# A change to a kernel

A Trainium2 kernel in Tile. Each change is traced through the code before it is run; then its result is given, and at the end why.

## The inputs

The reference program's inputs, by name, type and shape:

~~~text
x: float32 [2708, 128]
adj: float32 [2708, 2708]
L0_gnn_W: float32 [128, 128]
L0_gnn_b: float32 [128]
L1_gnn_Wq: float32 [1024, 128]
L1_gnn_Wk: float32 [1024, 128]
L1_gnn_Wv: float32 [1024, 128]
L1_gnn_Wo: float32 [128, 1024]
L2_gnn_W_n: float32 [128, 128]
L2_gnn_b_n: float32 [128]
L2_gnn_W_c: float32 [128, 128]
L2_gnn_b_c: float32 [128]
L2_gnn_gamma: float32 [128]
L2_gnn_beta: float32 [128]
L3_gnn_weight: float32 [128, 128]
L3_gnn_bias: float32 [128]
L3_gnn_w1: float32 [128, 256]
L3_gnn_b1: float32 [128]
~~~

## The kernel

This version passes the check below. Parts that the changes do not touch are left out, as marked.

~~~python
from contextlib import ExitStack
from itertools import chain
import concourse.bass as bass
import concourse.tile as tile
from concourse import mybir
from concourse.masks import make_identity
from concourse._compat import with_exitstack
FP = mybir.dt.float32
AF = mybir.ActivationFunctionType
ALU = mybir.AluOpType
AX = mybir.AxisListType
PSUM = bass.MemoryType.PSUM
DRAM = bass.MemoryType.DRAM
P = 128
BF = mybir.dt.bfloat16
BK = 512
HEAD = 8
GRP = 4
SLOT = 32
KS = 16
SEG = 5
CAND = 8 * SEG
ROOM = (16, 9, 8, 7, 7, 7, 6, 6, 6, 5, 5, 5, 5, 4, 4, 4, 4, 3, 3, 3, 2, 2)
STAY = 8
I32 = mybir.dt.int32
U32 = mybir.dt.uint32
MOST = 2.0**15
# ... lines 28 to 34 stand in the diff
def gnn4_kernel(
    ctx: ExitStack,
    tc: tile.TileContext,
    x: bass.AP,
    adj: bass.AP,
    w0: bass.AP,
    b0: bass.AP,
    wq: bass.AP,
# ... lines 43 to 56 left out
):
    nc = tc.nc
    N, C = x.shape
    assert C == P
    HD = wq.shape[0]
    assert HD == C * HEAD
    KC = HD // P
    NG = C // GRP
    rows = _cuts(N, P)
    NT = len(rows)
    NF = N // P
    REM = N - NF * P
    cols = _cuts(N, BK)
    NC = len(cols)
    assert NC <= 6
    assert NT == len(ROOM)
    EPS = 1e-5
    const = ctx.enter_context(tc.tile_pool(name="const", bufs=1))
    keep = ctx.enter_context(tc.tile_pool(name="keep", bufs=1))
    dram = ctx.enter_context(tc.tile_pool(name="dram", bufs=1, space=DRAM))
    ident = const.tile([P, P], FP, name="ident")
    make_identity(nc, ident)
    ones = const.tile([P, P], FP, name="ones")
    nc.gpsimd.memset(ones, 1.0)
    eps = const.tile([P, 1], FP, name="eps")
    nc.gpsimd.memset(eps, EPS)
    x_sb = keep.tile([P, NT, C], FP, name="x_sb")
    deg = keep.tile([P, NT], FP, name="deg")
    nc.gpsimd.memset(deg, 1.0)
    REC = 2 * KS + 1
    rec = keep.tile([P, NT, REC], I32, name="rec")
# ... lines 88 to 90 left out
    for t, (r0, _) in enumerate(rows):
        nc.gpsimd.iota(rec[:, t, 2 * KS :], pattern=[[0, 1]], base=r0, channel_multiplier=1)
    srt = keep.tile([P, NT, REC], I32, name="srt")
# ... lines 94 to 97 left out
    full = keep.tile([P, 1], FP, name="full")
    below = keep.tile([P, 2 * NT], FP, name="below")
    nc.gpsimd.memset(below, 0.0)
    ovf = keep.tile([1, 1], I32, name="ovf")
    few = keep.tile([P, 1], FP, name="few")
    flag = keep.tile([1, 2], I32, name="flag")
    seg_w = -(-N // SEG)
    segs = [(c0, min(seg_w, N - c0)) for c0 in range(0, N, seg_w)]
    assert len(segs) == SEG
    eighth = keep.tile([P, SEG], FP, name="eighth")
    nc.gpsimd.memset(eighth, 0.0)
    def neighbours(t, sz, a, pool, seg0, at48):
        cv = pool.tile([P, 2, CAND], FP, name="n_cv")
        ci = pool.tile([P, CAND], I32, name="n_ci")
        for i, (c0, w) in enumerate(segs):
            nc.vector.max(cv[:sz, 0, 8 * i : 8 * i + 8], a[:sz, c0 : c0 + w])
        yield
        for i, (c0, w) in enumerate(segs):
# ... lines 116 to 119 left out
        for i in range(0, KS, 8):
            v = nval[:sz, t, i : i + 8]
            src = cv[:sz, i // 8]
            nc.vector.max(v, src)
            nc.vector.max_index(pos[:sz, i : i + 8].bitcast(U32), v, src)
            if i + 8 < KS:
                nc.vector.match_replace(cv[:sz, 1], v, src, 0.0)
# ... lines 127 to 200 left out
        for t, (_, sz) in enumerate(rows):
# ... lines 202 to 207 left out
        for t, (_, sz) in enumerate(rows):
# ... lines 209 to 213 left out
        for t0, tw in _cuts(NT, 4):
# ... lines 215 to 227 left out
    with ExitStack() as ph:
        lp = ph.enter_context(tc.tile_pool(name="l0", bufs=1))
# ... lines 230 to 232 left out
        tp = ph.enter_context(tc.tile_pool(name="l0_adjT", bufs=STAY))
        ps = ph.enter_context(tc.tile_pool(name="l0_ps", bufs=3, space=PSUM))
        pm = ph.enter_context(tc.tile_pool(name="l0_pm", bufs=2, space=PSUM))
# ... lines 236 to 255 left out
        def turned(t, a, both):
            sz = rows[t][1]
            at = tp.tile([P, NT, P], FP, name="a_tr")
# ... lines 259 to 277 left out
        with tc.manual_schedule():
# ... lines 279 to 316 left out
            for t0, tw in _cuts(NT, 4):
                hg = hp.tile([P, 4, C], FP, name="h_1", bufs=2)
                part = [(t - t0, rows[t][1]) for t in range(t0, t0 + tw)]
# ... lines 320 to 442 left out
            def product(t):
                sz = rows[t][1]
                at = there.pop(t)
# ... lines 446 to 459 left out
            def positive(t):
                at = there.pop(t)
# ... lines 462 to 503 left out
    VW = HEAD + 1
    QKV = 3 * HEAD + 1
    q_at, k_at, v_at = (slice(i * HEAD, (i + 1) * HEAD) for i in range(3))
# ... lines 507 to 510 left out
    more_n = dram.tile([NT * P, C, VW], FP, name="more_n")
    o_g = dram.tile([NG, P, GRP * NT * VW], FP, name="o_g")
    WHOLE = N // NT
    LEFT = N - WHOLE * NT
    assert WHOLE < P and 0 < LEFT < NT
# ... lines 516 to 522 left out
    def store_group(eng, g, src):
        flat = o_d[g * GRP * N : (g + 1) * GRP * N].rearrange("(i n) k -> i n k", n=N)
        even = WHOLE // 16 * 16
        for p0, p1, nt in ((0, even, NT), (even, WHOLE, NT), (WHOLE, WHOLE + 1, LEFT)):
            eng.dma_start(
                flat[:, p0 * NT : p0 * NT + (p1 - p0) * nt].rearrange(
                    "i (p t) k -> p i (t k)", t=nt
                ),
                src[p0:p1, :, :nt].rearrange("p i t k -> p i (t k)"),
            )
    def store_nodes(eng, dst, src):
        eng.dma_start(dst.rearrange("(p t) k -> p t k", t=NT), src)
    top = keep.tile([P, 4], FP, name="top")
    most2 = keep.tile([P, 2, C], FP, name="most2")
    x1_d = dram.tile([N, C], FP, name="x1_d")
    store_rows(nc.sync, x1_d, x_sb)
    def in_order(pool, ps):
        B = KS + 1
# ... lines 541 to 543 left out
        nc.vector.reduce_sum(cnt, on, axis=AX.X)
# ... lines 545 to 554 left out
        nc.vector.tensor_tensor(
            is_in, is_in, cnt[:, None].to_broadcast([P, B, NT]), ALU.is_equal
# ... lines 557 to 559 left out
        W = B * NT
        pt = ps.tile([P, BK], FP, name="s_tot", tag="tr")
        nc.tensor.matmul(pt[:, :W], ones, flat_in, start=True, stop=True)
        acc = [pool.tile([P, W], FP, name=f"s_acc{i}") for i in range(2)]
        nc.vector.memset(acc[0][:, :1], 0.0)
        nc.vector.tensor_copy(acc[0][:, 1:], pt[:, : W - 1])
        pt = ps.tile([P, BK], FP, name="s_pre", tag="tr")
        nc.tensor.matmul(pt[:, :W], up, flat_in, start=True, stop=True)
        pre = pool.tile([P, W], FP, name="s_before")
        nc.vector.tensor_copy(pre, pt[:, :W])
# ... lines 570 to 572 left out
        while w < W:
            nc.vector.tensor_copy(b[:, :w], a[:, :w])
            nc.vector.tensor_tensor(b[:, w:], a[:, w:], a[:, : W - w], ALU.add)
# ... lines 576 to 578 left out
        nc.vector.tensor_tensor(a, a, pre, ALU.add)
        nc.vector.tensor_tensor(a, a, flat_in, ALU.mult)
        place = pool.tile([P, NT], FP, name="s_place")
        nc.vector.reduce_sum(
            place, a.rearrange("p (b t) -> p t b", t=NT), axis=AX.X
        )
        at = pool.tile([P, NT], I32, name="s_at")
        nc.vector.tensor_copy(at, place)
        yield
        for t, (_, sz) in enumerate(rows):
            nc.gpsimd.indirect_dma_start(
                out=list_d,
                out_offset=bass.IndirectOffsetOnAxis(ap=at[:sz, t : t + 1], axis=0),
                in_=rec[:sz, t],
                in_offset=None,
# ... lines 594 to 599 stand in the diff
        op = ph.enter_context(tc.tile_pool(name="l1o", bufs=1))
        ps = ph.enter_context(tc.tile_pool(name="l1p_ps", bufs=2, space=PSUM))
        pm = ph.enter_context(tc.tile_pool(name="l1p_pm", bufs=6, space=PSUM))
        zero = lp.tile([NT * P - N, QKV], FP, name="zero")
        nc.gpsimd.memset(zero, 0.0)
        nc.sync.dma_start(qkv_d[N * P :], zero)
        HALF = C // 2
        with tc.manual_schedule():
            ots = [op.tile([P, C, QKV], FP, name=f"qkv{i}") for i in range(3)]
# ... lines 609 to 617 stand in the diff
                        pq = pm.tile([P, BK], FP, name="qkv_ps", tag="mm")
                        nc.tensor.matmul(
                            pq[:sz],
                            hT[:, r0 : r0 + sz],
                            wT[i][:, c0 * HEAD : (c0 + HALF) * HEAD],
                            start=True,
                            stop=True,
                        )
                        to = ot[:sz, c0 : c0 + HALF, i * HEAD : (i + 1) * HEAD]
                        got_ = pq[:sz].rearrange("p (c h) -> p c h", h=HEAD)
                        n += 1
                        if n % 2:
                            nc.scalar.mul(to, got_, scale)
                        else:
                            nc.vector.tensor_scalar_mul(to, got_, scale)
                            next(sort, None)
# ... lines 634 to 640 left out
    def load_wo(lp, wk_pool, ps, tag):
# ... lines 642 to 644 left out
        for k0, kw in _cuts(KC, 4):
            pt = ps.tile([P, 4, C], FP, name="wo_ps", tag="tr")
            for k in range(kw):
                nc.tensor.transpose(pt[:, k], wo_nat[:, (k0 + k) * P : (k0 + k + 1) * P], ident)
# ... lines 649 to 651 left out
    def project_out(both, turn_bank, sum_bank, woT, t):
        r0, sz = rows[t]
# ... lines 654 to 658 left out
        while turning:
            yield 1
        turning.append(t)
        pt = turn_bank()
        for k in range(KC):
            nc.tensor.transpose(
                pt[:, k // 4, (k % 4) * P : (k % 4) * P + sz],
                nat[:sz, k * P : (k + 1) * P],
                ident[:sz, :sz],
            )
        for j in range(KC // 4):
            nc.scalar.copy(
# ... lines 671 to 676 left out
        while adding:
            yield 1
        adding.append(t)
# ... lines 680 to 684 left out
        yield SOON
        nc.vector.tensor_tensor(x_sb[:sz, t], x_sb[:sz, t], po[:sz], ALU.add)
        yield 1
        adding.remove(t)
    LOAD, SOON = 6, 2
    with ExitStack() as ph:
        lp = ph.enter_context(tc.tile_pool(name="l1_c", bufs=1))
        kp = ph.enter_context(tc.tile_pool(name="l1_k", bufs=2))
# ... lines 693 to 699 stand in the diff
        ps_g = ph.enter_context(tc.tile_pool(name="l1_psg", bufs=2, space=PSUM))
        ps_v = ph.enter_context(tc.tile_pool(name="l1_psv", bufs=1, space=PSUM))
# ... lines 702 to 785 stand in the diff
            for _ in range(8):
                yield
            for e, at in enumerate((q_at, k_at)):
                sq = lp.tile([P, GRP, NT, HEAD], FP, name="sq")
                nc.scalar.activation(sq, raw[:, :, :, at], AF.Square)
                yield
                n2 = sm.tile([P, GRP, NT], FP, name="n2")
                nc.vector.reduce_sum(n2, sq, axis=AX.X)
                nc.vector.tensor_reduce(
# ... lines 795 to 820 stand in the diff
            def load(j):
                raws[j] = big.tile([P, GRP, NT, QKV], FP, name="n_raw", tag="big")
                load_group(nc.sync, raws[j], j)
            for j in range(2):
                load(j)
                yield
            for j in range(NG):
                if j + 2 < NG:
                    load(j + 2)
                raw = raws.pop(j)
# ... lines 831 to 835 left out
                for dst, src in (
                    (kv[:, :, j % 2, :, 0], k_at),
                    (kv[:, :, j % 2, :, 1], v_at),
                    (qn[:, :, j % 2], q_at),
                ):
                    nc.scalar.copy(dst, raw[:, :, :, src].rearrange("p i t k -> p t i k"))
                    yield
                    yield
                if j % 2:
                    hs = slice((j - 1) * GRP, (j + 1) * GRP)
                    store_nodes(
                        nc.sync,
                        kv_n[:, hs].rearrange("n i k -> n (i k)"),
                        kv.rearrange("p t j i e k -> p t (j i e k)"),
                    )
                    store_nodes(
                        nc.sync,
                        q_n[:, hs].rearrange("n i k -> n (i k)"),
# ... lines 854 to 856 left out
        def sorted_rows():
# ... lines 858 to 860 left out
            over = sm.tile([P, NT, KS], FP, name="s_over", bufs=1)
            nc.gpsimd.memset(over, 0.0)
            for t, room in enumerate(ROOM):
# ... lines 864 to 867 left out
            nc.vector.tensor_reduce(
                full, over.rearrange("p t k -> p (t k)"), axis=AX.X, op=ALU.max
# ... lines 870 to 872 left out
        def from_neighbours():
# ... lines 874 to 881 left out
            def load(b):
                t, s0, w = todo[b]
                r0, sz = rows[t]
                if s0 == 0:
                    qs[t] = tm.tile([P, C, HEAD], FP, name="c_q", tag="c_q")
                    nc.gpsimd.indirect_dma_start(
# ... lines 888 to 890 left out
                        in_offset=bass.IndirectOffsetOnAxis(ap=s_row[:sz, t], axis=0),
                    )
                kvs[b] = big.tile([P, S, C, 2, HEAD], FP, name="c_kv", tag="big")
                for e in range(w):
                    nc.gpsimd.indirect_dma_start(
# ... lines 896 to 898 left out
                        in_offset=bass.IndirectOffsetOnAxis(
                            ap=s_nbr[:sz, t, s0 + e : s0 + e + 1], axis=0
                        ),
                    )
            zs, vs = {}, {}
            def logits(b):
# ... lines 905 to 907 left out
                nc.gpsimd.tensor_tensor(zs[b][:sz], kvs[b][:sz, 0, :, 0], qs[t][:sz], ALU.mult)
# ... lines 909 to 922 left out
            def values(b):
                t, s0, w = todo[b]
                sz = rows[t][1]
                c, kv = cs.pop(b)[:sz], kvs.pop(b)
                vs[b] = z = tm.tile([P, 2, BK // HEAD, HEAD], FP, name="c_v", tag="c_v")
                nc.vector.tensor_tensor(
# ... lines 929 to 931 left out
                    .to_broadcast([sz, 2, C // 2, HEAD]),
                    ALU.mult,
                )
                if s0:
                    nc.vector.tensor_tensor(dens[t][:sz], dens[t][:sz], c, ALU.add)
            def added(b):
                t, s0, w = todo[b]
                sz = rows[t][1]
                z = vs.pop(b)
                if s0 == 0:
                    accs[t] = ps_v.tile([P, 2, BK], FP, name="v_ps")
                for j in range(2):
                    nc.tensor.matmul(
                        accs[t][:sz, j],
                        ident[:sz, :sz],
# ... lines 947 to 950 left out
                if s0 + w == ROOM[t]:
                    done.append(t)
            def store():
                while done:
                    t = done.pop()
                    sz = rows[t][1]
                    acc = lp.tile([P, C, VW], FP, name="c_acc", tag="n_kv", bufs=2)
                    nc.scalar.copy(
                        acc[:sz, :, :HEAD],
                        accs.pop(t)[:sz].rearrange("p j (c k) -> p (j c) k", k=HEAD),
                    )
                    nc.scalar.copy(acc[:sz, :, HEAD], dens.pop(t)[:sz])
                    nc.gpsimd.indirect_dma_start(
                        out=more_n.rearrange("n c k -> n (c k)"),
                        out_offset=bass.IndirectOffsetOnAxis(ap=s_row[:sz, t], axis=0),
# ... lines 966 to 969 left out
            if REM:
                none = tm.tile([P, C // 2 * VW], FP, name="none", tag="tmp")
# ... lines 972 to 1002 left out
        def normalise(g, ring):
            last = g == NG - 1
            if ring == "tm":
                co = tm.tile([P, NT, GRP, VW], FP, name="r_more", tag="c_q")
                ro = tm.tile([P, NT, GRP, VW], FP, name="r_raw", tag="tmp")
            else:
                both = big.tile([P, 2, NT, GRP, VW], FP, name="r_both", tag="big")
                ro, co = both[:, 0], both[:, 1]
            if not last:
                nc.sync.dma_start(ro.rearrange("p t i k -> p (t i k)"), o_g[g])
            nc.sync.dma_start(
                co.rearrange("p t i k -> p t (i k)"),
                more_n[:, g * GRP : (g + 1) * GRP].rearrange("(p t) i k -> p t (i k)", t=NT),
            )
            yield LOAD
# ... lines 1018 to 1027 stand in the diff
            yield SOON
            rs = sm.tile([P, NT, GRP], FP, name="r_rs")
            on = co.rearrange("p t i k -> p (t i k)")[:, : GRP * NT * HEAD].rearrange(
                "p (i t k) -> p i t k", i=GRP, t=NT
            )
            nc.vector.reciprocal(rs, ro[:, :, :, HEAD])
            nc.vector.tensor_tensor(
                on.rearrange("p i t k -> p t i k"),
                ro[:, :, :, :HEAD],
                rs[:, :, :, None].to_broadcast([P, NT, GRP, HEAD]),
                ALU.mult,
            )
            yield SOON
            store_group(nc.sync, g, on)
            yield SOON
        woT = load_wo(lp, big, ps_t, "big")
        first = chain(by_node(), sorted_rows(), from_neighbours())
# ... lines 1045 to 1047 left out
        for t, (r0, sz) in enumerate(rows):
            need = min((((r0 + sz) * P - 1) // N) // GRP, NG - 1)
            while done <= need:
                beside.append((done, done, True))
                done += 1
                while late and late[0][1] <= done - 3:
                    beside.append(late.pop(0))
            late.append((t, need, False))
# ... lines 1056 to 1059 left out
        HOLD = 10**6
        def turn_bank():
            return ps_v.tile([P, 2, BK], FP, name="v_ps")
        def sum_bank():
            return ps_c.tile([P, 2, S, C], FP, name="c_c")[:, 0, 0]
        def projected(t, ring):
# ... lines 1066 to 1071 left out
            yield from project_out(both, turn_bank, sum_bank, woT, t)
        def begin(summed):
# ... lines 1074 to 1076 left out
            last = norm and i == NG - 1
# ... lines 1078 to 1081 left out
            for ring in ("tm",) if last else ("tm", "big") if norm else ("cv", "big"):
                if len(rings[ring]) < room[ring]:
                    beside.pop(0)
                    gen = normalise(i, ring) if norm else projected(i, ring)
                    entry = [gen, None, need if norm else NG, True]
                    rings[ring].append(entry)
                    under_way.append(entry)
                    return entry
            return None
        def step(n, summed):
            entry = next((e for e in under_way if e[1] <= n), None)
            if entry is None:
                entry = begin(summed)
            if entry is None:
                return False
            wait = next(entry[0], None)
            if wait is None:
                entry[3] = False
                under_way.remove(entry)
                for ring in rings.values():
                    while ring and not ring[0][3]:
                        ring.pop(0)
            else:
                entry[1] = n + wait
            return True
        def run(gen):
            for _ in gen:
                pass
        mid = NT // 2
# ... lines 1111 to 1117 stand in the diff
            nc.gpsimd.memset(b, 1.0)
        wide = [lp.tile([P, (TM - 1) * VW * B_ALL + P], FP, name=f"y{i}") for i in range(2)]
        mwp = [lp.tile([P, P], FP, name=f"mw{i}") for i in range(2)]
        for b in wide + mwp:
            nc.gpsimd.memset(b, 0.0)
        def mul_v(o, x, y):
            nc.vector.tensor_tensor(o, x, y, ALU.mult)
# ... lines 1125 to 1149 stand in the diff
            )
            nc.scalar.copy(y[:, :T, :, 0], v)
            mul_g(
                y[:, :T, :, 1:],
                bks[d % 2][:, t0:t1, None, 1:B_ALL].to_broadcast([P, T, VW, HEAD]),
# ... lines 1155 to 1181 stand in the diff
                  for a, b in [(x, b1) for x in range(b0, b1, 4)]]
        NCH = len(chunks)
        def turn(d, c):
            h, t0, n = chunks[c]
            pt = ps_t.tile([P, 4, P], FP, name="f_ps", tag="tr")
            for m in range(n):
                nc.tensor.transpose(pt[:, m], fqs[d][:, t0 + m], ident)
            fts[d, c] = ftp.tile([P, 4, P], FP, name="fT")
            nc.scalar.copy(fts[d, c][:, :n], pt[:, :n])
        def evaluate(d, c):
            h, t0, n = chunks[c]
            g, i = d // GRP, d % GRP
            if g not in ros:
                ros[g] = kp.tile([P, NT, GRP, VW], FP, name="o_raw")
            pg = ps_g.tile([P, 4, BK // 4], FP, name="g_ps")
            ft = fts.pop((d, c))
            for m in range(n):
                nc.tensor.matmul(
                    pg[:, m],
                    ft[:, m],
                    mws[d],
# ... lines 1203 to 1205 left out
            z = tm.tile([P, 4, VW, B_ALL], FP, name="z")
            nc.vector.tensor_tensor(
                z[:, :n],
                pg[:, :n, : B_ALL * VW].rearrange("p t (k b) -> p t k b", k=VW),
                bqs[d % 2][:, t0 : t0 + n, None, :B_ALL].to_broadcast([P, n, VW, B_ALL]),
                ALU.mult,
            )
            nc.vector.reduce_sum(
                ros[g][:, t0 : t0 + n, i],
                z[:, :n],
                axis=AX.X,
            )
        def bounds():
            nc.vector.memset(top, 0.0)
            p2 = sm.tile([C, 2], FP, name="p2")
            for e in range(2):
                pt = ps_t.tile([P, BK], FP, name="g_tr", tag="tr")
                nc.tensor.transpose(pt[:C, :P], most2[:, e], ident)
                nc.vector.tensor_reduce(p2[:, e : e + 1], pt[:C, :P], axis=AX.X, op=ALU.max)
                yield
            nc.vector.tensor_tensor(top[:, 0:1], p2[:, 0:1], p2[:, 1:2], ALU.mult)
            nc.vector.tensor_tensor(top[:, 1:2], p2[:, 0:1], p2[:, 1:2], ALU.max)
            yield
            nc.vector.tensor_reduce(top[:, 2:3], nval, axis=AX.XY, op=ALU.max)
            nc.vector.tensor_reduce(top[:, 3:4], nval, axis=AX.XY, op=ALU.min)
            yield
            low = sm.tile([P, 1], FP, name="low")
            nc.vector.tensor_scalar_mul(top[:, 3:4], top[:, 3:4], -1.0)
            nc.vector.tensor_reduce(low, below, axis=AX.X, op=ALU.max)
            nc.vector.tensor_tensor(top[:, 3:4], top[:, 3:4], low, ALU.max)
            nc.vector.tensor_tensor(top[:, 3:4], top[:, 3:4], full, ALU.max)
            nc.vector.tensor_reduce(low, eighth, axis=AX.X, op=ALU.max)
            nc.vector.tensor_tensor(top[:, 3:4], top[:, 3:4], low, ALU.max)
            yield
            pt = ps_t.tile([P, BK], FP, name="g_tr", tag="tr")
            nc.tensor.transpose(pt[:4, :P], top, ident)
            t4 = sm.tile([4, 1], FP, name="top4")
            nc.vector.tensor_reduce(t4, pt[:4, :P], axis=AX.X, op=ALU.max)
            yield
            pt = ps_t.tile([P, BK], FP, name="g_tr", tag="tr")
            nc.tensor.transpose(pt[:1, :4], t4, ident[:4, :4])
            bnd = sm.tile([1, 6], FP, name="bound")
# ... lines 1248 to 1253 left out
            nc.vector.tensor_tensor(bnd[:, 4:5], bnd[:, 4:5], bnd[:, 2:3], ALU.mult)
            nc.vector.tensor_scalar(bnd[:, 1:2], bnd[:, 1:2], MOST**2, None, ALU.is_le)
            nc.vector.tensor_tensor(bnd[:, 4:5], bnd[:, 4:5], bnd[:, 1:2], ALU.mult)
            nc.vector.tensor_scalar(bnd[:, 5:6], bnd[:, 3:4], 0.0, None, ALU.is_le)
            nc.vector.tensor_scalar(ovf, bnd[:, 5:6], -1.0, 1.0, ALU.mult, ALU.add)
            yield
            pt = ps_t.tile([P, BK], FP, name="g_tr", tag="tr")
            nc.tensor.matmul(pt[:, :1], ones[0:1], bnd[:, 5:6], start=True, stop=True)
            nc.vector.tensor_copy(few, pt[:, :1])
            nc.vector.tensor_tensor(bnd[:, 4:5], bnd[:, 4:5], bnd[:, 5:6], ALU.mult)
            nc.vector.tensor_scalar(flag[:, 0:1], bnd[:, 4:5], -1.0, 1.0, ALU.mult, ALU.add)
            nc.vector.tensor_scalar(
                flag[:, 1:2], bnd[:, 4:5], -float(C), float(C), ALU.mult, ALU.add
            )
        limits = bounds()
        with tc.manual_schedule():
# ... lines 1270 to 1281 stand in the diff
                moments(0, h, 0, TM)
                with_values(1, h)
            weighted(0)
            third, half = -(-mid // 3), -(-(NT - mid) // 2)
            at = [(0, a, a + third) for a in range(0, mid, third)]
            at += [(1, a, a + half) for a in range(0, NT - mid, half)]
            assert len(at) < NCH
            for d in range(D):
                asked = queries(d + 1) if d + 1 < D else iter(())
                for c in range(NCH):
                    if d + 2 < D and c == 0:
                        while len(got) <= (d + 2) // GRP:
# ... lines 1294 to 1300 stand in the diff
                    if d + 1 < D and c == len(at):
                        weighted(d + 1)
                    if c + 1 < NCH:
                        turn(d, c + 1)
                    elif d + 1 < D:
                        turn(d + 1, 0)
                    evaluate(d, c)
                    for _ in range(3 if c < 4 else NCH * 3):
                        next(asked, None)
                    if d + 1 < D and c < len(at):
                        moments(d + 1, *at[c])
                    if d + 2 < D and c in (2, NCH - 1):
                        with_values(d + 2, int(c > 2))
                    if soon and next(soon[0], "done") == "done":
                        soon.pop(0)
                    n += 1
                    owed += PACE
                    while owed >= 1 and first is not None:
                        owed -= 1
                        if next(first, "done") == "done":
                            first = None
                    if first is None:
# ... lines 1323 to 1325 left out
                    if d >= D - 3:
                        next(limits, None)
                g = d // GRP
                if d % GRP == GRP - 1 and g < NG - 1:
                    sums(g, ros.pop(g))
                if (d + 2) % GRP == 0 and (d + 2) // GRP + 1 < NG:
                    soon.append(prepare((d + 2) // GRP + 1, got))
# ... lines 1333 to 1336 left out
            while beside or under_way:
                if not step(n, NG):
# ... lines 1339 to 1345 left out
    with ExitStack() as ph:
        lp = ph.enter_context(tc.tile_pool(name="l2", bufs=1))
        wk_pool = ph.enter_context(tc.tile_pool(name="l2w", bufs=2))
        ap = ph.enter_context(tc.tile_pool(name="l2_adj", bufs=4))
        natural = []
        def rows_of_adj2(t):
# ... lines 1352 to 1354 left out
            natural.append(a)
        with tc.tile_pool(name="l2_ps0", bufs=2, space=PSUM) as ps:
# ... lines 1357 to 1366 left out
            nc.vector.tensor_tensor(bias, bias, bc_sb, ALU.add)
# ... lines 1368 to 1373 left out
        with ExitStack() as gh:
# ... lines 1375 to 1381 left out
            with tc.For_i(0, heads) as d:
                nat = []
                for at in (q_at, k_at, slice(2 * HEAD, QKV)):
                    a = gp.tile([P, NT, at.stop - at.start], FP, name=f"g_nat{len(nat)}")
                    load_rows(nc.sync, a, qkv_d[bass.ds(d * N, N), at])
                    nat.append(a)
                q, k, v = nat
                kT = gp.tile([HEAD, N], FP, name="g_kT")
                for t, (r0, sz) in enumerate(rows):
                    pt = g_t.tile([P, BK], FP, name="g_tr", tag="tr")
# ... lines 1392 to 1452 left out
        with tc.tile_pool(name="l2_pa", bufs=1, space=PSUM) as pa:
# ... lines 1454 to 1488 left out
        with tc.tile_pool(name="l3_g4", bufs=NC) as g4, tc.tile_pool(
            name="l3_ln", bufs=2, space=PSUM
        ) as p_ln, tc.tile_pool(name="l3_ab", bufs=2, space=PSUM) as p_ab, tc.manual_schedule():
# ... lines 1492 to 1494 left out
            def column(c):
                c0, cw = cols[c]
                t0 = c0 // P
                part = [(t - t0, rows[t][1]) for t in range(t0, min(t0 + BK // P, NT))]
# ... lines 1499 to 1577 left out
    with ExitStack() as ph:
# ... lines 1579 to 1600 left out
        with tc.tile_pool(name="l3_more", bufs=2) as mp, tc.tile_pool(
            name="l3_once", bufs=1
        ) as m1, tc.tile_pool(name="l3_mps", bufs=1, space=PSUM) as ps:
# ... lines 1604 to 1609 left out
            with tc.For_i(0, nc.values_load(ovf, min_val=0, max_val=1)):
# ... lines 1611 to 1633 left out
                with tc.For_i(0, rounds):
                    for t, (r0, sz) in enumerate(rows):
# ... lines 1636 to 1652 left out
                        row = mp.tile([P, 1], I32, name="row_i")
# ... lines 1654 to 1696 left out
        sm = ph.enter_context(tc.tile_pool(name="l3_sm", bufs=2))
        ps = ph.enter_context(tc.tile_pool(name="l3_ps", bufs=3, space=PSUM))
        pm = ph.enter_context(tc.tile_pool(name="l3_pm", bufs=3, space=PSUM))
        for t, (_, sz) in enumerate(rows):
            row = bass.IndirectOffsetOnAxis(ap=s_row[:sz, t], axis=0)
# ... lines 1702 to 1752 left out
~~~

## The check

Each version is built for the chip and then run in the instruction-level simulator with its race detector on. The run must end, and the outputs must be finite and agree with the reference within bounds. A version can fail by a data race, a semaphore race, a deadlock, NaN or inf, wrong values, a read of memory that it has not written, or a refusal by the build. The simulator fills memory that was never written with NaN and refuses most reads of bytes that still belong to an earlier tile. Tile gives a tile its slot at its first write; tiles of one tag take their slots in the order in which the code first writes them, while other ready work may be reordered; a deadlock over slots is found when the kernel is built.

## Change 1, to the kernel above

~~~diff
--- before.py
+++ after.py
@@ -28,7 +28,9 @@
 MAX_ADJ = 37
 MAX_LOGIT = 0.25
 C1, C2, C3, C4 = 0.99999065, 0.500008, 0.16730228, 0.04159059
-F_ALL, B_ALL = 128, 9
+F_ALL, B_ALL = 85, 9
+LIN, ZZZ, XZ, YYY, XXX = 6, 7, 11, 17, 27
+ZZ, YYZ, ZZX, YY, XXY, XX = 37, 40, 52, 61, 67, 85
 def _cuts(n, w):
     return [(s, min(w, n - s)) for s in range(0, n, w)]
 @with_exitstack
@@ -594,6 +596,83 @@
             )
             if t % 2:
                 yield
+    W = keep.tile([P, B_ALL], FP, name="W")
+    def weights(pool, psum):
+        r = pool.tile([1, 5, F_ALL], FP, name="w_r")
+        one, by_z, by_y, by_x, mult = (r[:, i] for i in range(5))
+        def put(row, v, o, n):
+            nc.gpsimd.memset(row[:, o : o + n], v)
+        put(one, C3, 0, F_ALL)
+        put(one, 1.0, 0, 1)
+        put(one, 0.0, 1, LIN)
+        put(one, 2.0 * C2, XZ, 6)
+        put(one, C2, ZZ, 3)
+        put(one, 3.0 * C3, YYZ, 21)
+        put(one, C2, YY, 6)
+        put(one, 3.0 * C3, XXY, 18)
+        yield
+        put(by_z, C4, 0, F_ALL)
+        put(by_z, C1, 0, 1)
+        put(by_z, 2.0 * C2, 1, 3)
+        put(by_z, 0.0, 4, 3)
+        put(by_z, 0.0, XZ, 6)
+        put(by_z, 4.0 * C4, XXX, 10)
+        put(by_z, 0.0, ZZ, 3)
+        put(by_z, 6.0 * C4, YYZ, 12)
+        put(by_z, 3.0 * C4, ZZX, 9)
+        put(by_z, 0.0, YY, 6)
+        put(by_z, 12.0 * C4, XXY, 18)
+        yield
+        put(by_y, C4, 0, F_ALL)
+        put(by_y, C1, 0, 1)
+        put(by_y, 0.0, 1, 3)
+        put(by_y, C2, 4, 3)
+        put(by_y, 4.0 * C4, ZZZ, 4)
+        put(by_y, 6.0 * C3, XZ, 6)
+        put(by_y, 3.0 * C3, ZZ, 3)
+        put(by_y, 3.0 * C4, YYZ, 12)
+        put(by_y, 12.0 * C4, ZZX, 9)
+        put(by_y, 0.0, YY, 6)
+        put(by_y, 6.0 * C4, XXY, 18)
+        yield
+        put(by_x, C4, 0, F_ALL)
+        put(by_x, C1, 0, 1)
+        put(by_x, C2, 1, LIN)
+        put(by_x, 3.0 * C3, XZ, 6)
+        put(by_x, 4.0 * C4, YYY, 10)
+        put(by_x, 0.0, ZZ, 3)
+        put(by_x, 12.0 * C4, YYZ, 12)
+        put(by_x, 6.0 * C4, ZZX, 9)
+        put(by_x, 3.0 * C3, YY, 6)
+        put(by_x, 3.0 * C4, XXY, 18)
+        yield
+        put(mult, 1.0, 0, F_ALL)
+        for o, n in ((ZZZ, 4), (YYY, 10), (XXX, 10)):
+            put(mult, 3.0, o + 1, 2)
+            if n > 4:
+                put(mult, 3.0, o + 4, 5)
+                put(mult, 6.0, o + 5, 1)
+        yield
+        for o, n, w in ((ZZ, 3, 1), (YY, 6, 1), (YYZ, 6, 2), (ZZX, 3, 3), (XXY, 6, 3)):
+            put(mult, 2.0, o + w, w)
+            if n > 3:
+                put(mult, 2.0, o + 3 * w, 2 * w)
+        yield
+        nc.vector.tensor_tensor(
+            r[:, :4], r[:, :4], r[:, 4:5].to_broadcast([1, 4, F_ALL]), ALU.mult
+        )
+        yield
+        pt = psum.tile([P, BK], FP, name="w_col", tag="mm")
+        for i in range(4):
+            nc.tensor.matmul(
+                pt[:F_ALL, i : i + 1], r[:, i], ones[0:1, 0:1], start=True, stop=True
+            )
+        nc.vector.tensor_copy(W[:F_ALL, 0:1], pt[:F_ALL, 0:1])
+        for i, (b, n) in enumerate(((1, 2), (3, 3), (6, 3))):
+            nc.vector.tensor_copy(
+                W[:F_ALL, b : b + n], pt[:F_ALL, i + 1 : i + 2].to_broadcast([F_ALL, n])
+            )
+        yield
     with ExitStack() as ph:
         lp = ph.enter_context(tc.tile_pool(name="l1p", bufs=1))
         so = ph.enter_context(tc.tile_pool(name="l1p_so", bufs=1))
@@ -609,9 +688,12 @@
             for ot in ots:
                 nc.gpsimd.memset(ot[:, :, 3 * HEAD :], 1.0)
             sort = in_order(so, ps)
+            weigh_rows = weights(lp, pm)
             n = 0
             for t, (r0, sz) in enumerate(rows):
                 ot = ots[t % 3]
+                if t > 2:
+                    next(weigh_rows, None)
                 for i in range(3):
                     scale = (C**-0.5, 1.0, 1.0)[i]
                     for c0 in (0, HALF):
@@ -693,7 +775,6 @@
         big = ph.enter_context(tc.tile_pool(name="l1_big", bufs=3))
         tm = ph.enter_context(tc.tile_pool(name="l1_tm", bufs=2))
         sm = ph.enter_context(tc.tile_pool(name="l1_sm", bufs=2))
-        fp = ph.enter_context(tc.tile_pool(name="l1_f", bufs=2))
         ftp = ph.enter_context(tc.tile_pool(name="l1_ft", bufs=3))
         ps_t = ph.enter_context(tc.tile_pool(name="l1_pst", bufs=1, space=PSUM))
         ps_m = ph.enter_context(tc.tile_pool(name="l1_psm", bufs=1, space=PSUM))
@@ -702,84 +783,43 @@
         ps_q = ph.enter_context(tc.tile_pool(name="l1_psq", bufs=1, space=PSUM))
         ps_c = ph.enter_context(tc.tile_pool(name="l1_psc", bufs=1, space=PSUM))
         cw = lp.tile([P, NT, KS], FP, name="c_w")
-        B_W = 29
-        def features(mul, k, b, f, kp=None, other=None):
+        B_W = B_ALL
+        def features(mul, k, b, f, kp):
             n, T = k.shape[:2]
-            kp = k if kp is None else kp
-            kh = kp.rearrange("p t (h e) -> p t h e", h=2)
-            ks = k.rearrange("p t (h e) -> p t h e", h=2)
-            two, two_s = (a.rearrange("p t (x w) -> p t x w", w=2) for a in (kp, k))
-            inn = b[:, :, 9:21].rearrange("p t (h e) -> p t h e", h=2)
-            crs = b[:, :, 21:29].rearrange("p t (h e) -> p t h e", h=2)
-            mul2, kp2 = (mul, kp) if other is None else other
-            kh2 = kp2.rearrange("p t (h e) -> p t h e", h=2)
-            nc.scalar.copy(b[:, :, 1:9], k)
-            nc.scalar.copy(f[:, :, :8], k)
-            nc.scalar.activation(inn[:, :, :, :4], ks, AF.Square)
-            mul(
-                inn[:, :, :, 4:6],
-                two[:, :, :, 0].rearrange("p t (h x) -> p t h x", h=2),
-                two_s[:, :, :, 1].rearrange("p t (h x) -> p t h x", h=2),
-            )
-            yield
-            for a in range(2):
+            gs = kp.rearrange("p t (g e) -> p t g e", g=3)
+            hs = k.rearrange("p t (g e) -> p t g e", g=3)
+            two = f[:, :, ZZ : ZZ + 3 * (YY - ZZ)].rearrange("p t (g w) -> p t g w", g=3)
+            cub = f[:, :, ZZZ : ZZZ + 3 * (XXX - YYY)].rearrange("p t (g w) -> p t g w", g=3)
+            first, second, third = gs[..., 0:1], gs[..., 1:2], gs[:, :, 0:2, 2:3]
+            nc.scalar.copy(b[:, :, 1:9], k[:, :, :8])
+            nc.scalar.copy(f[:, :, 1 : 1 + LIN], k[:, :, 2:8])
+            mul(two[..., 0:2], first.to_broadcast([n, T, 3, 2]), hs[..., 0:2])
+            yield
+            mul(two[..., 2:3], second, hs[..., 1:2])
+            yield
+            mul(two[:, :, 1:, 3:5], third.to_broadcast([n, T, 2, 2]), hs[:, :, 1:, 0:2])
+            yield
+            mul(two[:, :, 1:, 5:6], third, hs[:, :, 0:2, 2:3])
+            yield
+            mul(cub[..., 0:3], first.to_broadcast([n, T, 3, 3]), two[..., 0:3])
+            yield
+            mul(cub[..., 3:4], second, two[..., 2:3])
+            yield
+            mul(cub[:, :, 1:, 4:10], third.to_broadcast([n, T, 2, 6]), two[:, :, 1:, 0:6])
+            yield
+            for o, w, left, right in (
+                (XZ, 3, k[:, :, 5:8], kp[:, :, 0:2]),
+                (YYZ, 6, f[:, :, YY : YY + 6], kp[:, :, 0:2]),
+                (ZZX, 3, f[:, :, ZZ : ZZ + 3], kp[:, :, 5:8]),
+                (XXY, 6, f[:, :, XX : XX + 6], kp[:, :, 2:5]),
+            ):
+                v = right.shape[2]
                 mul(
-                    crs[:, :, :, 2 * a : 2 * a + 2],
-                    kh[:, :, :, 2:4],
-                    ks[:, :, :, a : a + 1].to_broadcast([n, T, 2, 2]),
+                    f[:, :, o : o + w * v].rearrange("p t (a b) -> p t a b", a=w),
+                    left[:, :, :, None].to_broadcast([n, T, w, v]),
+                    right[:, :, None].to_broadcast([n, T, w, v]),
                 )
                 yield
-            o = 8
-            for h in range(2):
-                mul(
-                    f[:, :, o : o + 16].rearrange("p t (a b) -> p t a b", a=4),
-                    kh[:, :, h, :, None].to_broadcast([n, T, 4, 4]),
-                    inn[:, :, h, None, :4].to_broadcast([n, T, 4, 4]),
-                )
-                yield
-                o += 16
-            three = f[:, :, o : o + 8].rearrange("p t (h a b) -> p t h a b", h=2, a=2)
-            for a in range(2):
-                mul(
-                    three[:, :, :, a],
-                    kh[:, :, :, 2 - 2 * a : 4 - 2 * a],
-                    inn[:, :, :, 4 + a : 5 + a].to_broadcast([n, T, 2, 2]),
-                )
-                yield
-            o += 8
-            for src, w in ((inn, 6), (crs, 4)):
-                for h in range(2):
-                    m, of = (mul2, kh2) if w == 6 and h else (mul, kh)
-                    m(
-                        f[:, :, o : o + 4 * w].rearrange("p t (a b) -> p t a b", a=w),
-                        src[:, :, h, :, None].to_broadcast([n, T, w, 4]),
-                        of[:, :, 1 - h, None, :].to_broadcast([n, T, w, 4]),
-                    )
-                    yield
-                    o += 4 * w
-            assert o == F_ALL
-        def weights():
-            W = lp.tile([P, B_ALL], FP, name="W")
-            r = sm.tile([1, F_ALL], FP, name="w_r")
-            nc.vector.memset(r, 6.0)
-            nc.vector.memset(r[:, 8:40], 3.0)
-            nc.vector.memset(r[:, :8], 1.0)
-            for o in (48, 72):
-                nc.vector.memset(r[:, o : o + 16], 3.0)
-            for h in range(2):
-                for e in range(4):
-                    o = 8 + 16 * h + 5 * e
-                    nc.vector.memset(r[:, o : o + 1], 1.0)
-            pt = ps_t.tile([P, BK], FP, name="w_t", tag="tr")
-            nc.tensor.matmul(pt[:, :1], r, ones[0:1, 0:1], start=True, stop=True)
-            m = sm.tile([P, 1], FP, name="w_m")
-            nc.vector.tensor_copy(m, pt[:, :1])
-            nc.vector.memset(W[:, 0:1], C3)
-            nc.vector.memset(W[:, 1:], C4)
-            nc.vector.tensor_scalar_mul(W, W, m)
-            nc.vector.memset(W[:8, 0:1], C1)
-            nc.vector.memset(W[:8, 1:], C2)
-            return W
         def prepare(g, got):
             raw = kp.tile([P, GRP, NT, QKV], FP, name="raw")
             load_group(nc.sync, raw, g)
@@ -795,26 +835,9 @@
                     most2[:, e, g * GRP : (g + 1) * GRP], n2, axis=AX.X, op=ALU.max
                 )
                 yield
-            v = raw[:, :, :, 2 * HEAD :]
-            part = sm.tile([P, GRP, VW], FP, name="v_part")
-            nc.vector.reduce_sum(part, v.rearrange("p i t k -> p i k t"), axis=AX.X)
-            yield
-            yield
-            pt = ps_t.tile([P, BK], FP, name="v_t", tag="tr")
-            to = pt[:, : GRP * VW]
-            flat = part.rearrange("p i k -> p (i k)")
-            nc.tensor.matmul(to, ones[:WHOLE], flat[:WHOLE], start=True, stop=False)
-            for t in range(LEFT):
-                nc.tensor.matmul(to, edge, v[:, :, t], start=False, stop=t == LEFT - 1)
-            vs = sm.tile([P, GRP, VW], FP, name="v_sum")
-            nc.vector.tensor_copy(vs.rearrange("p i k -> p (i k)"), pt[:, : GRP * VW])
-            got.append((raw, vs))
+            got.append(raw)
             yield
         def sums(g, ro):
-            vs = got[g][1]
-            nc.gpsimd.tensor_tensor(
-                ro, ro, vs[:, None].to_broadcast([P, NT, GRP, VW]), ALU.add
-            )
             nc.sync.dma_start(o_g[g], ro.rearrange("p t i k -> p (t i k)"))
         def by_node():
             raws = {}
@@ -1018,10 +1041,6 @@
             if last:
                 while len(got) < NG:
                     yield SOON
-                nc.gpsimd.tensor_tensor(
-                    co, co, got[g][1][:, None].to_broadcast([P, NT, GRP, VW]), ALU.add
-                )
-                yield HOLD
                 nc.gpsimd.tensor_tensor(ro, ros.pop(g), co, ALU.add)
             else:
                 nc.gpsimd.tensor_tensor(ro, ro, co, ALU.add)
@@ -1111,7 +1130,6 @@
         parts = [(0, mid), (mid, NT)]
         PACE = 1.5
         TM = max(b - a for a, b in parts)
-        W = weights()
         bks = [lp.tile([P, NT, B_W], FP, name=f"bk{i}") for i in range(2)]
         bqs = [lp.tile([P, NT, B_W], FP, name=f"bq{i}") for i in range(2)]
         for b in bks + bqs:
@@ -1125,25 +1143,28 @@
         def mul_g(o, x, y):
             nc.gpsimd.tensor_tensor(o, x, y, ALU.mult)
         got = []
-        edge = lp.tile([P, P], FP, name="edge")
-        nc.vector.tensor_copy(edge, ident[:, WHOLE : WHOLE + 1].to_broadcast([P, P]))
+        fkp, fqp = ([lp.tile([P, NT, P], FP, name=f"f{e}{i}") for i in range(2)] for e in "kq")
+        for b in fkp:
+            nc.gpsimd.memset(b[:, :, 0:1], 1.0)
+        for b in fqp:
+            nc.gpsimd.memset(b[:, :, 0:1], 1.0)
+            nc.gpsimd.memset(b[:, :, F_ALL:], 0.0)
         fks, ys, fqs, fts, pms, mws, ros = {}, {}, {}, {}, {}, {}, {}
         D = NG * GRP
         copied = {}
-        def copies(dk, dq):
-            kq = ps_q.tile([P, 2, NT, HEAD], FP, name="kq_ps")
-            for i, (what, d, at) in enumerate((("k", dk, k_at), ("q", dq, q_at))):
-                if d is not None and d < D:
-                    nc.scalar.copy(kq[:, i], got[d // GRP][0][:, d % GRP, :, at])
-                    copied[what, d] = kq[:, i]
+        def of_head(d, at):
+            return got[d // GRP][:, d % GRP, :, at.start : at.stop + 1]
+        def copies(d):
+            copied[d] = ps_q.tile([P, NT, HEAD + 1], FP, name="q_ps")
+            nc.scalar.copy(copied[d][:, :, :HEAD], of_head(d, q_at)[:, :, :HEAD])
         def keys(d):
-            k = got[d // GRP][0][:, d % GRP, :, k_at]
-            fks[d] = fp.tile([P, NT, F_ALL], FP, name="fk")
-            yield from features(mul_g, k, bks[d % 2], fks[d], other=(mul_v, copied.pop(("k", d))))
+            k = of_head(d, k_at)
+            fks[d] = fkp[d % 2]
+            yield from features(mul_g, k, bks[d % 2], fks[d], k)
         def with_values(d, h):
             t0, t1 = parts[h]
             T = t1 - t0
-            v = got[d // GRP][0][:, d % GRP, t0:t1, 2 * HEAD :]
+            v = got[d // GRP][:, d % GRP, t0:t1, 2 * HEAD :]
             ys[d, h] = wide[h]
             y = wide[h][:, : TM * VW * B_ALL].rearrange(
                 "p (t k b) -> p t k b", t=TM, k=VW
@@ -1155,27 +1176,26 @@
                 v[:, :, :, None].to_broadcast([P, T, VW, HEAD]),
             )
         def queries(d):
-            k = got[d // GRP][0][:, d % GRP, :, q_at]
-            fqs[d] = fp.tile([P, NT, F_ALL], FP, name="fq")
-            yield from features(mul_v, k, bqs[d % 2], fqs[d], copied.pop(("q", d)))
+            fqs[d] = fqp[d % 2]
+            yield from features(mul_v, of_head(d, q_at), bqs[d % 2], fqs[d], copied.pop(d))
         def moments(d, h, n0, n1):
             if d not in pms:
                 pms[d] = ps_m.tile([P, BK], FP, name="m_ps")
             for t in range(*parts[h])[n0:n1]:
                 m, sz = t - parts[h][0], WHOLE + (t < LEFT)
                 nc.tensor.matmul(
-                    pms[d][:, :P],
-                    fks[d][:sz, t],
-                    ys[d, h][:sz, m * VW * B_ALL : m * VW * B_ALL + P],
+                    pms[d][:F_ALL, :F_ALL],
+                    fks[d][:sz, t, :F_ALL],
+                    ys[d, h][:sz, m * VW * B_ALL : m * VW * B_ALL + F_ALL],
                     start=t == 0,
                     stop=t == NT - 1,
                 )
         def weighted(d):
             mws[d] = mwp[d % 2]
             nc.vector.tensor_tensor(
-                mws[d][:, : VW * B_ALL].rearrange("p (k b) -> p k b", k=VW),
-                pms.pop(d)[:, : B_ALL * VW].rearrange("p (k b) -> p k b", k=VW),
-                W[:, None].to_broadcast([P, VW, B_ALL]),
+                mws[d][:F_ALL, : VW * B_ALL].rearrange("p (k b) -> p k b", k=VW),
+                pms.pop(d)[:F_ALL, : B_ALL * VW].rearrange("p (k b) -> p k b", k=VW),
+                W[:F_ALL, None].to_broadcast([F_ALL, VW, B_ALL]),
                 ALU.mult,
             )
         chunks = [(h, a, min(4, b - a)) for h, (b0, b1) in enumerate(parts)
@@ -1270,12 +1290,11 @@
             run(prepare(0, got))
             soon = [prepare(1, got)]
             n, owed = 0, 0
-            copies(0, 0)
+            copies(0)
             run(keys(0))
             for h in range(2):
                 with_values(0, h)
             run(queries(0))
-            copies(1, None)
             run(keys(1))
             turn(0, 0)
             for h in range(2):
@@ -1294,7 +1313,7 @@
                             run(soon.pop(0))
                         keyed = keys(d + 2)
                     if c == 0 and d + 1 < D:
-                        copies(d + 2, d + 1)
+                        copies(d + 1)
                     if d + 2 < D:
                         for _ in range(5 if c < 2 else NCH * 3):
                             next(keyed, None)
~~~

### Trace

1. Hunks in order.
 - `F_ALL` goes 128→85, with new column offsets.
 - New `weights(pool, psum)`: tile `w_r` [1,5,85], PSUM tile `w_col` tag "mm", and `W` in `keep`.
 - `weigh_rows` is stepped in the row loop.
 - Pool `fp` is removed.
 - `B_W` goes 29→9 and `features` is rewritten.
 - `prepare` and `sums` lose the v sums, and `got` now holds `raw` alone.
 - `normalise` loses an add and `yield HOLD` on its `last` path.
 - `edge` is replaced by `fkp`, `fqp`.
 - `copies` now makes `q_ps` [P,NT,9].
 - `moments` and `weighted` use 85 rows.
 - The priming and loop calls of `copies` change.

2. Do the feature columns overlap? Pieces: 0; 1–6; ZZZ 7–10; XZ 11–16; YYY 17–26; XXX 27–36; ZZ 37–39; YYZ 40–51; ZZX 52–60; YY 61–66; XXY 67–84. The total is 85. `two` has stride 24 from 37 (37, 61, 85) and `cub` has stride 10 from 7. Group 0 of `cub` is written only in `0:3` and `3:4`, and group 0 of `two` only in `0:2` and `2:3`, so XZ and YYZ stay clear. XX sits at 85–90, beyond `F_ALL` but inside the 128-wide tile.

3. Does the 3×3 view of nine elements mix in a foreign ninth value? `first` takes elements 0,3,6; `second` takes 1,4,7; `third = gs[:, :, 0:2, 2:3]` takes 2,5. `hs` is used at 0,1,3,4,6,7 and 2,5. Element 8 is never touched, so the unwritten ninth column of `q_ps` is not read. The groups are z={0,1}, y={3,4,2}, x={6,7,5}, matching `kp[:, :, 0:2]`, `2:5`, `5:8`.

4. Do the weights still give the quartic?
 - Degree 2: zy comes from `by_z` 2·C2 on the linear y columns; yx is C2 from `by_y` plus C2 from `by_x`; zx is 2·C2 in XZ.
 - Degree 3: xyz is `6.0 * C3` on XZ; z²y is 3·C3 on ZZ; x²z is 3·C3 on XZ.
 - Degree 4: z³x is C4 (ZZZ by x) plus 3·C4 (ZZX by z), which is 4; yx³ is C4+3·C4; z²y² is 6; zyx² is 12; y³x is 4.
 - `mult` for YYY comes out 1,3,3,1,3,6,3,3,3,1, which is the multinomial count in the order written. Pair factors are 1,2,1,2,2,1.
 No coefficient is off.

5. Is `W` complete before use? `weights` has eight yields; `t > 2` gives 19 steps of 22. The four `start=True` matmuls write separate columns of one bank and none accumulates. By the Trainium skill's PSUM page, `first_mm` clears bits and leaves data, so earlier columns survive. Rows 85–127 of `W` are unwritten, but `weighted` reads `W[:F_ALL, None]`.

6. Can stale columns reach a result? `fq` columns 85–90 carry XX, but rows 85–127 of `mws` remain zero from the `mwp` memset, since `weighted` writes `[:F_ALL, : VW * B_ALL]`. Columns 91–127 of `fqp` are zeroed. `moments` reads only `:F_ALL` of `fkp`. Its moving slice ends at (TM-1)·81+85, inside the `wide` width (TM-1)·81+128.

7. Engine legality: `mul_g` now receives k from SBUF only, so GpSimd does not touch PSUM. `mul_v` gets one PSUM operand (`kp`) and one SBUF operand. The VectorE limit of one PSUM tensor input is kept.

8. Loop timing, with NT=22: mid=11, NCH=6, `at` has five entries. `queries` has 11 yields; c=0..3 give 12 steps, so it ends before `turn(d + 1, 0)` at c=5. `keyed` gets 5+5 and then 18 steps. `fkp[d % 2]` is rewritten for d+2 after head d's moments, which were issued during iteration d-1. `q_ps` is first written at c=0, after the previous queries ended. Nothing waits in a circle.

9. Space: the four 11,264-byte feature buffers replace four of the same size; `bk`/`bq` shrink. `w_r` adds 1,700 bytes in the earlier phase, whose total cannot be formed.

10. Removed v sums: the constant term now has column 0 of `f` (1.0) against `b` column 0 (1.0), with `one` weight 1.0 times v. That replaces the v sums in `sums` and in the last normalise.

11. Removed `yield HOLD`: what waited there? `HOLD = 10**6`, and `step` sets `entry[1] = n + wait`, so the generator was parked until after the head loop. What follows it is `nc.gpsimd.tensor_tensor(ro, ros.pop(g), co, ALU.add)` with g=31. `ros[31]` is created by `evaluate` at d=124 and filled one `i = d % GRP` at a time, ending at d=127, c=5.

12. Does `while len(got) < NG: yield SOON` replace the hold? `prepare(31, got)` is appended when (d+2)//4+1=31, i.e. at d=118, and the loop forces it before head 124's keys, at d=122, c=0. So `got` has 32 entries before even `ros[31]` exists. The wait covers the raw load, not the evaluation.

13. Could the last normalise be started only in the tail, with `step(n, NG)`? The admission lines in `begin` are left out. The printed lines argue against it: a poll of `got` and a million-step park have a use only for a generator begun inside the head loop, and `last` is computed in `begin` before those lines. The queue order puts it right after normalise 30, which depends on `sums(30, …)` at the end of d=123. With `yield LOAD` of 6 steps, a start near d=124 resumes near d=125.

14. Consequence at d=125: the pop hands GpSimd a tile [P,22,4,9] in which only heads 0 and perhaps 1 are written. Slots `i` = 2,3 of this `o_raw` buffer have no write by this tile, so the read meets an older tile's bytes. Tile can order only against writes already issued. Later, `if g not in ros` is true again, so a second `o_raw` tile takes the remaining heads and nothing sums it. A resume before evaluate(124, 0) would instead be a missing key at build, a narrower window.

15. Weighing: the feature algebra, weights and PSUM uses hold. The fault is the lost hold: a premature read of the last group's partly written `ros` tile, met before wrong values could be compared. The uncertainty is the unseen admission condition. The forecast is a refused read of unwritten or foreign bytes.

Verdict before the run: it reads memory that it has not written, or goes out of bounds (chance of passing: 27 in 100).

### Result

The version read memory that it had not written, or went out of bounds.

~~~text
RuntimeError: Attempt to read data for sbuf tensor o_raw_24755 (id: 2600) accessed memory that's potentially conflicting with
  - o_raw_23277 (line 1215, id: 2450)
~~~

## Trying a fix

Steps 11 to 14 found it: without `yield HOLD`, `ros.pop(g)` can feed the add before `evaluate` has filled the tile. The message's `o_raw_24755` is likely group 31's tile, and `o_raw_23277` an earlier `o_raw` tile whose bytes its unwritten parts still hold.

~~~diff
--- before.py
+++ after.py
@@ -1042,4 +1042,5 @@
                 while len(got) < NG:
                     yield SOON
+                yield HOLD
                 nc.gpsimd.tensor_tensor(ro, ros.pop(g), co, ALU.add)
             else:
~~~

The last `normalise` parks again until the head loop has ended, so `ros.pop(g)` takes a tile with all four heads written. The removed value sum stays removed. The park stands where the passing version had it and adds no tile, so the left-out tail code likely resumes it as before. The remaining risk is a second fault in the new features, weights or slot order that the stopped run hid; the trace found none in the algebra. Chance of passing: 86 in 100.

The patched version passed the check.

The run confirms that the restored `yield HOLD` closes the fault and the check met no second fault behind it; the patched version was not run on a chip. It is a cure: the add again follows the writes of all four heads. Only the deleted park is taken back. The poll `while len(got) < NG` stays, though this path no longer uses `got`. That the left-out tail code resumes the park was a guess, which the pass bears out.

## Why change 1 failed

The rule that decides is the stated check: most reads of bytes that still belong to an earlier tile are refused, and this one was. The remaining poll could not keep to it, because it follows the raw loads and not the writes of `evaluate`. Before the change, `HOLD = 10**6` parked the generator past the head loop, so the `reduce_sum` of every head was issued before the read.

A chip would be harmed too (not run). Group 31 would be summed with stale head columns, and after the pop `if g not in ros` would open a second tile that nothing sums.

The trace in hindsight. The forecast was right, and steps 11, 12 and 14 decided it: the lost park, a poll that covers only the raw load, a partly written tile.

Step 13 is unsupported where it says "The queue order puts it right after normalise 30", and false for most of the N that the asserts allow. `beside.append(late.pop(0))` runs inside the same loop. With NT=22 and `assert WHOLE < P`, N is at least 2689 and at most 2815, and for N up to 2779 tile 18 has need 28, so its projection stands between 30 and 31. For a larger N the quoted sentence holds; here N is 2708, and it is false.

Step 13 also rested on the left-out admission lines of `begin`, and the start "near d=124" and the written heads of step 14 were guesses. The result settles that the resume came too early, after the tile existed; it does not tell at which head. The patched version keeps the feature algebra, the weights and the PSUM uses and passes, so what steps 2 to 7 concluded of them held.

To carry over. When a generator loses a park before reading a tile that a loop fills piece by piece, check that the remaining wait covers the last piece's write, not merely the arrival of the loop's inputs.
